# Transformer block with attention and a three-layer MLP on each side

A Trainium2 kernel in raw Bass, and a series of changes to it. Each change is traced through the code, then its result is given.

The builder lays the steps in one list, `work`, and each engine then walks that list in order and emits its own part. `numbers.lay` gives each PSUM fill a bank, its `mm_done`, `act_done` and `dve_done` counts, and the counts of the bank's last reader. During attention the PE computes scores in banks 0-3, sums values in banks 4-5, and between them lays pairs of fills in banks 6 and 7. `pe_pair` feeds the two banks of a pair from the two 64-row halves of the array and swaps halves midway, with the semaphore `halves` ordering the swap. ScalarE takes the exponentials, VectorE evacuates the fills, and SP moves keys, queries, results and blocks.

## The inputs

The reference program's inputs, by name, type and shape:

~~~text
L0_attn_x: float32 [2, 2048, 256]
L0_attn_wq: float32 [16, 256, 16]
L0_attn_bq: float32 [16, 1, 16]
L0_attn_wk: float32 [16, 256, 16]
L0_attn_bk: float32 [16, 1, 16]
L0_attn_wv: float32 [16, 256, 16]
L0_attn_bv: float32 [16, 1, 16]
L0_attn_wo: float32 [256, 256]
L0_attn_bo: float32 [256]
L0_ffn_k0: bool [512, 1024]
L0_ffn_k1: bool [1024, 1024]
L0_ffn_k2: bool [1024, 256]
L0_ffn_s0: float32 []
L0_ffn_s1: float32 []
L0_ffn_s2: float32 []
~~~

## The kernel

This version passes the check below. Parts that the changes do not touch are left out, as marked.

~~~python
import math
from contextlib import ExitStack
from dataclasses import dataclass, replace
import concourse.bass as bass
from concourse import mybir
F32 = mybir.dt.float32
F16 = mybir.dt.float16
BF16 = mybir.dt.bfloat16
U8 = mybir.dt.uint8
U16 = mybir.dt.uint16
I32 = mybir.dt.int32
ACT = mybir.ActivationFunctionType
ALU = mybir.AluOpType
AX = mybir.AxisListType
P = 128
BANK = 512
EPS = 1e-5
@dataclass
class Step:
    kind: str
    u: int = 0
    m: int = 0
# ... lines 23 to 37 left out
    def last(self):
        return self.hi == self.n
FILLS = {
# ... lines 41 to 52 left out
    def __init__(self):
        self.mm = self.act = self.dve = self.turn = 0
        self.held = [(0, 0)] * 8
    def lay(self, s, ring):
        n, helped, alone = FILLS[s.kind]
        s.lo, s.hi, s.n = 0, n, n
        s.bank = ring[self.turn % len(ring)]
        self.turn += 1
        s.free_act, s.free_dve = self.held[s.bank]
        add_act, add_dve = helped if s.on_act else alone
        self.mm, self.act, self.dve = self.mm + 1, self.act + add_act, self.dve + add_dve
        s.mm, s.act, s.dve, s.hi_dve = self.mm, self.act, self.dve, self.dve - 1
        self.held[s.bank] = (self.act if add_act else 0, self.dve if add_dve else 0)
def build(nc, x, wq, bq, wk, bk, wv, bv, wo_t, bo, k0, k1, k2, s0, s1, s2, out):
# ... lines 67 to 83 left out
    SAFE_SCORE = 60.0
    score_scale = float(hd) ** -0.5
    SAFE_NORMS = 0.98 * SAFE_SCORE * 2.0 / score_scale
    QK_SCALE = 1024.0
    RING = 4
    PROBS = 16
    GROUP = 4
    STEP_BANKS = 2 * GROUP
# ... lines 92 to 95 left out
    O_ZEROED = 1
    SCORES = [0, 1, 2, 3]
    O_BANKS = [4, 5]
    SHARED = [6, 7]
    def projections(u):
        return [Step("qk", u, n) for n in range(2 * kd)] + [Step("v", u, m) for m in range(2)]
    def norm_turn(kind, u):
        steps = [Step("norm", u, kind), Step("xn", u, kind)]
        if kind == 1 or u:
            steps += [Step("split", u, kind), Step("flip", u, kind)]
        return steps
    def turns(kind, u):
        return [Step(kind, u, k) for k in range(kd)]
    def from_attention(u):
        return ([Step("fetch", u, half) for half in range(kd)],
                [Step("heads", u, c) for c in range(kd * tpb)], [Step("out", u, m) for m in range(2)])
# ... lines 112 to 165 left out
    WHOLE = [in_turn[(i - sum(ahead_of_attention)) % len(in_turn)] for i in range(len(in_turn))]
# ... lines 167 to 169 left out
    def lay(s, ring, on_act):
        s.on_act = on_act
        if s.kind in FILLS:
            numbers.lay(s, ring)
        find[s.kind, s.u, s.m] = s
        work.append(s)
    while not (side[0].kind == "l2" and side[0].u == qblocks + 1):
        lay(side.pop(0), WHOLE, True)
    GAP = {"l1": 4, "l2": 4, "l3": 8, "qk": 1, "v": 2, "out": 2}
    o_left = numbers.held[O_BANKS[1]]
    LONG = {"norm": 1.0, "xn": 0.3, "split": 0.4, "flip": 1.0, "merge": 0.4, "heads": 0.26, "peak": 0.3}
    waiting, held, moves, loaded_in_parts = [], [], [], []
    def lay_idle(n):
        while side and side[0].kind not in GAP:
# ... lines 184 to 195 left out
    def lay_fetch():
        s = held.pop(0)
        lay(s, SHARED, False)
        before = sum(f.kind == "part" for f in moves)
        moves[before:before] = [Step("part", s.u, s.m, lo=part) for part in range(2 * FETCH_PARTS)]
    def lay_move(after):
        s = moves.pop(0)
        s.after = after
        work.append(s)
    def lay_long(most):
        def unfetched(s):
            return s.kind == "heads" and any(
                f.kind != "load" and (f.u, f.m) <= (s.u, s.m // tpb) for f in held + moves)
        while waiting and LONG[waiting[0].kind] <= most and not unfetched(waiting[0]):
            most -= LONG[waiting[0].kind]
            lay(waiting.pop(0), SHARED, False)
    def lay_pair(slots, narrow=False):
        s, t = side[0], side[1]
        if not s.n:
# ... lines 215 to 225 left out
    KEY_PARTS = 4
    GROUP_SCORES = group_steps * STEP_BANKS // 2
    KEY_TURNS = [5 * k // 2 for k in range(2 * (KEY_PARTS + 1))]
    MOVE_TURNS = [turn + 1 for turn in KEY_TURNS] + [25, 27, 29, 31]
    FETCH_PARTS = 2
    scores_left = [numbers.held[bank] for bank in SCORES]
    def lay_score(no, narrow=False):
        n, pair = divmod(no, STEP_BANKS // 2)
        if pair == 0:
            work.append(Step("att", n))
        if no % GROUP_SCORES in KEY_TURNS and no // GROUP_SCORES + 1 < groups:
            work.append(Step("keys", no // GROUP_SCORES + 1, KEY_TURNS.index(no % GROUP_SCORES)))
        elif no % GROUP_SCORES in MOVE_TURNS and moves:
            lay_move(no)
        work.append(Step("score", n, pair, narrow=narrow))
    def lay_values(tile):
        work.append(Step("values", tile // 2, tile % 2))
    def lay_turn(n):
        lay_idle(n)
        if side[0].kind != "l2":
            lay_long(math.inf)
        else:
            lay_long(1.0)
    def lay_column():
        if side[0].kind in ("sq", "range"):
            lay(side.pop(0), SHARED, False)
    lay_score(0)
    lay_score(1)
    lay_turn(0)
    lay_pair(5)
    lay_score(2)
    lay_pair(5)
    lay_score(3)
    lay_pair(6)
    def lay_one_step(n):
        lay_turn(n)
        gap = GAP[side[0].kind]
        for pair in range(2):
            lay_pair(gap, True)
            lay_score(4 * n + pair, True)
        for tile in range(2):
            lay_values(2 * (n - 1) + tile)
            lay_score(4 * n + 2 + tile, True)
    def lay_two_steps(n):
        lay_turn(n)
        gap, narrow = GAP[side[0].kind], side[0].kind != "l3"
        for pair in range(4):
            lay_pair(gap, narrow)
            lay_score(4 * n + pair, narrow)
        if side[0].kind == "l2" and side[0].n:
            lay_long(1.0)
        for tile in range(4):
            lay_values(2 * (n - 1) + tile)
            if tile == 2:
                lay_column()
            if n + 1 < att_steps:
                lay_score(4 * n + 4 + tile, True)
    for n in range(1, att_steps, 2):
        if side[0].kind == "l1" and n + 1 < att_steps:
            lay_one_step(n)
            lay_one_step(n + 1)
        else:
            lay_two_steps(n)
        if (n + 1) % group_steps == 0 and n + 1 < att_steps:
            work.append(Step("o", n // group_steps))
        if n == group_steps * (groups // 2) - 7:
            assert ("v", blocks - 1, 1) in find
    work.append(Step("o", groups - 1))
    while held:
        lay_fetch()
    while moves:
        lay_move(0)
    lay_long(math.inf)
    if side[0].n:
        lay_pair(2 * side[0].n - side[0].hi)
    work.append(Step("att_end"))
    tail_at = len(work)
    TAIL = SCORES + SHARED + O_BANKS[1:]
    numbers.turn = 0
    numbers.held[O_BANKS[1]] = (0, 0)
    while side:
        s = side.pop(0)
        lay(s, TAIL, True)
# ... lines 309 to 315 left out
            lay(Step("load", redo + i), WHOLE, True)
    for i in range(blocks):
        u = redo + i
        for s in norm_turn(1, u) + [Step("merge", u)] + [Step("gqk", u, n) for n in range(2 * kd)] + [
                Step("v", u, 0), Step("v", u, 1)]:
            lay(s, WHOLE, True)
        lay(Step("load", u + RING - 1), WHOLE, True)
    again_b = len(work)
    done_inputs = (numbers.mm, numbers.act, numbers.dve)
    redo_out = redo + blocks
    for i in range(blocks):
        u = redo_out + i
        fetch, divide, project = from_attention(u)
        for s in fetch + divide + project + norm_turn(2, u) + [Step("l1", u, m) for m in range(kh)] + [
                Step("l2", u, m) for m in range(kh)] + [Step("l3", u, t) for t in range(tpb // per_bank)]:
            lay(s, WHOLE, True)
        if u + RING - 1 < redo_out + blocks:
            lay(Step("load", u + RING - 1), WHOLE, True)
    def block_of(u):
        return u % blocks
    changes_before, changes = {}, 0
    for s in work:
        if s.mate and s.last():
            changes_before[s.mm] = changes
            changes += 4 if s.kind == "l3" else 2
    norm_no, place, read_before, last_read = {}, {}, {}, find["l1", 0, kh - 1].mm
    for s in work:
        if s.kind == "norm":
            norm_no[s.u, s.m] = len(norm_no)
            place[s.u, s.m] = 0 if s.m == 1 or s.u == 0 else 1
            if place[s.u, s.m]:
                read_before[s.u], last_read = last_read, find["l1", s.u, kh - 1].mm
    flip_no = {(s.u, s.m): no for no, s in enumerate(s for s in work if s.kind == "flip")}
    merge_no = {u: no for no, u in enumerate(s.u for s in work if s.kind == "merge")}
    splits_before, squares_read, splits, last_qk = {}, {}, 0, None
    for s in work:
        if s.kind == "split":
            squares_read[s.u, s.m] = find["sq", last_qk, 0].mm if last_qk is not None else 0
            splits += 1
        elif s.kind == "qk" and s.last() and s.m >= 2:
            splits_before[s.u, s.m], last_qk = splits, s.u
    stores, last_norm = {}, {}
    for s in work:
        if s.kind == "l3":
            stores[s.u] = 1
        if s.kind == "norm":
            last_norm[s.u] = norm_no[s.u, s.m]
    def stores_until(u):
        return 32 * sum(stores.get(v, 0) for v in range(u % RING, u + 1, RING))
    with ExitStack() as ctx:
        def sb(name, shape, dt):
            return ctx.enter_context(nc.sbuf_tensor(name, shape, dt))
        def sem(name):
            return ctx.enter_context(nc.semaphore(name))
        pe, dve, act, pool, sp = nc.tensor, nc.vector, nc.scalar, nc.gpsimd, nc.sync
        psum = ctx.enter_context(nc.psum_tensor("psum", [P, 8, BANK], F32))
# ... lines 372 to 422 left out
        def internal(name, shape, dt):
            return nc.dram_tensor(name, shape, dt, kind="Internal").ap()
# ... lines 425 to 434 left out
        k0_in = [sem(f"k0_in{k}") for k in range(kd)]
        k1_in = [sem(f"k1_in{n}") for n in range(kh // 2)]
        scal_in, factors, k2_in, weights_in = (sem(n) for n in ("scal_in", "factors", "k2_in", "weights_in"))
        piece_out = [sem(f"piece_out{n}") for n in range(2 * kd)]
        staged = [sem(f"staged{n}") for n in range(2)]
        o_out = [sem(f"o_out{n}") for n in range(2)]
        att_in = [sem(f"att_in{n}") for n in range(kd)]
        consts, scal_done, table_seed, table_ready = (
            sem(n) for n in ("consts", "scal_done", "table_seed", "table_ready"))
        w0_done, w1_act, w1_dve, w2_done, qk_scaled = (
            sem(n) for n in ("w0_done", "w1_act", "w1_dve", "w2_done", "qk_scaled"))
        mm_done, act_done, dve_done = sem("mm_done"), sem("act_done"), sem("dve_done")
        ln, ln_x, split, flipped, merged, squared, peaked, bo_added, halves = (
            sem(n) for n in ("ln", "ln_x", "split", "flipped", "merged", "squared", "peaked", "bo_added", "halves"))
        qk_sem, exp_sem, pv_sem = sem("qk"), sem("exp"), sem("pv")
        o_half, o_copied, den_inv, att_ready = sem("o_half"), sem("o_copied"), sem("den_inv"), sem("att_ready")
        g_zero, g_in, g_pe, g_max, g_mout, g_mrow, g_exp, g_pv, g_o = (
            sem(n) for n in ("g_zero", "g_in", "g_pe", "g_max", "g_mout", "g_mrow", "g_exp", "g_pv", "g_o"))
        g_out = [sem(f"g_out{n}") for n in range(2)]
        CONSTS = 6
        IDENT = 3
        FACTOR0, SCALARS = 4, 10
        WEIGHTS_IN = 16 * 10
        LN_STEPS = 2 * tpb + 13
        STAGE = 16 * 2 * (KEY_PARTS + 1)
        O_MOVE = 16 * 2 * GROUP
        x_tiles = x.rearrange("b s d -> (b s) d").rearrange("(t p) d -> p t d", p=P)
        x1_tiles = x1_dram.rearrange("(t p) d -> p t d", p=P)
        out_tiles = out.rearrange("b s d -> (b s) d").rearrange("(t p) d -> p t d", p=P)
        out_factor = scal[:, 15:16]
        def pieces_out(m, n):
            return 16 * n * (2 - m % 2)
        def wait_hi(engine, s):
            if s.on_act:
                engine.wait_ge(act_done, s.act)
            else:
                engine.wait_ge(dve_done, s.hi_dve)
        def x_loads(u):
            return sum(tpb if v in loaded_in_parts else 1 for v in range(u % RING, u + 1, RING) if v)
        def load_x(u):
            i = block_of(u)
            ts = slice(i * tpb, (i + 1) * tpb)
            sp.dma_start(x_sb[:, u % RING], (x_tiles if u < blocks else x1_tiles)[:, ts, :]).then_inc(x_in[u % RING], 16)
        def load_x_part(u, t):
            i = block_of(u)
            sp.dma_start(x_sb[:, u % RING, t, :], (x_tiles if u < blocks else x1_tiles)[:, i * tpb + t, :]
                         ).then_inc(x_in[u % RING], 16)
        def load_x0(queue, t):
            queue.dma_start(x_sb[:, 0, t, :], x_tiles[:, t, :]).then_inc(x0_in[t], 16)
        def act_loads():
            for t in range(1, tpb, 2):
                load_x0(act, t)
            for k in range(kd):
                act.dma_start(k0_raw[:, k::kd, :], k0.rearrange("(h k p) n -> p k h n", p=P, k=kd)[:, k]
                              ).then_inc(k0_in[k], 16)
        def sp_loads():
            for t in range(0, tpb, 2):
                load_x0(sp, t)
            for n, s in enumerate((s0, s1, s2)):
                sp.dma_start(scal[0:1, n:n + 1], s).then_inc(scal_in, 16)
            sp.wait_ge(x0_in[tpb - 1], 16)
            for n in range(kh // 2):
                sp.dma_start(k1_raw[:, 2 * n:2 * n + 2, :], k1.rearrange("(k p) n -> p k n", p=P)[:, 2 * n:2 * n + 2, :]
                             ).then_inc(k1_in[n], 16)
            sp.dma_start(k2_raw, k2.rearrange("(k p) n -> p k n", p=P)).then_inc(k2_in, 16)
            for dst, src in ((wq_sb, wq), (wk_sb, wk), (wv_sb, wv), (wo_sb, wo_t)):
                sp.dma_start(dst[:], src.rearrange("(k p) n -> p k n", p=P)).then_inc(weights_in, 16)
            for dst, src in ((bq_sb, bq), (bk_sb, bk)):
                for k in range(kd):
                    sp.dma_start(dst[:, k:k + 1], src[k * hpt:(k + 1) * hpt].rearrange("h a e -> (h e) a")
                                 ).then_inc(weights_in, 16)
            sp.dma_start(bv_sb[:], bv.rearrange("h a e -> a (h e)").broadcast_to((P, dim))).then_inc(weights_in, 16)
            sp.dma_start(bo_sb[:], bo.rearrange("(a n) -> a n", a=1).broadcast_to((P, dim))).then_inc(weights_in, 16)
            for u in range(1, RING - 1):
                load_x(u)
        def pool_constants():
# ... lines 511 to 524 left out
            pool.wait_ge(w1_dve, kh // 2)
            pool.tensor_scalar(w2[:], k2_raw, 2.0, -1.0, ALU.mult, ALU.add).then_inc(w2_done, 1)
            pool.wait_ge(weights_in, WEIGHTS_IN)
            for w in (wq_sb, wk_sb, bq_sb, bk_sb):
# ... lines 529 to 548 left out
        def dve_w0(m):
            cols = slice(*((0, hidden // 4), (hidden // 4, hidden // 2), (hidden // 2, hidden))[m])
            for k in range(kd):
                dve.wait_ge(k0_in[k], 16)
                dve.tensor_tensor(w0[:, k, cols], k0_raw[:, k, cols], k0_raw[:, kd + k, cols], ALU.subtract
                                  ).then_inc(w0_done, 1)
        def dve_w1():
            dve.wait_ge(scal_done, SCALARS)
            for k in range(1, kh, 2):
                dve.wait_ge(k1_in[k // 2], 16)
                dve.tensor_scalar(w1[:, k, :], k1_raw[:, k, :], scal[:, 13:14], scal[:, 14:15], ALU.mult, ALU.add
                                  ).then_inc(w1_dve, 1)
        def act_w1():
            act.wait_ge(scal_done, SCALARS)
            for k in range(0, kh, 2):
                act.wait_ge(k1_in[k // 2], 16)
                act.activation(w1[:, k, :], k1_raw[:, k, :], ACT.Identity, scale=scal[:, 13:14], bias=scal[:, 14:15]
                               ).then_inc(w1_act, 1)
        def pe_steps(steps):
            for s in steps:
# ... lines 569 to 574 left out
                elif s.kind == "att_end":
                    pe.wait_ge(exp_sem, exp_no(STEP_BANKS * att_steps - 1))
                elif s.mate:
                    pe_pair(s)
# ... lines 579 to 584 left out
        def pe_warm_up(n):
            for _ in range(n):
                pe.matmul(psum[:, find["turn_x", 0, 0].bank, 0:P], ident[:], ident[:], start=True, stop=True)
        def pe_factors():
            pe.wait_ge(consts, IDENT)
            pe_warm_up(8)
            pe.wait_ge(scal_in, 16 * 3)
            pe.matmul(psum[:, find["turn_x", 0, 1].bank, 0:3], ident[0:1, 0:1].broadcast_to((1, P)), scal[0:1, 0:3], start=True, stop=True
                      ).then_inc(factors, 1)
        def act_factors():
            act.wait_ge(factors, 1)
            act.activation(scal[:, 0:3], psum[:, find["turn_x", 0, 1].bank, 0:3], ACT.Copy).then_inc(factors, 1)
        def pe_turn_first():
            pe_warm_up(6)
            pe.wait_ge(factors, 2)
            for t in range(tpb):
                pe.wait_ge(ln_x, t + 1)
                for k in range(kd):
                    mm = pe.transpose(psum[:, find["turn_x", 0, k].bank, t * P:(t + 1) * P], xn[:, 0, t, k * P:(k + 1) * P],
                                      ident[:])
                    if t == tpb - 1:
                        mm.then_inc(mm_done, 1)
        def pe_fill(s):
            u, m, bank = s.u, s.m, s.bank
# ... lines 609 to 615 left out
            for j in range(s.lo, s.hi):
# ... lines 617 to 631 left out
                elif s.kind == "l2":
                    half, k = divmod(j, kh)
                    if m == 0 and half == 0:
                        wait_hi(pe, find["l1", u, k])
                        if u == 0 and k % 2 == 0:
                            pe.wait_ge(w1_act, k // 2 + 1)
                        if u == 0 and k % 2 == 1:
                            pe.wait_ge(w1_dve, k // 2 + 1)
                    if m == 0 and half == 1:
                        pe.wait_ge(dve_done, find["l1", u, k].dve)
                    mm = pe.matmul(psum[:, bank, :], w1[:, k, m * P:(m + 1) * P], (h0_hi, h0_lo)[half][:, k, :],
                                   start=(j == 0), stop=(j == s.n - 1))
                elif s.kind == "l3":
                    t, jj = divmod(j, 2 * kh)
                    half, k = divmod(jj, kh)
                    if m == 0 and t == 0 and half == 0:
                        wait_hi(pe, find["l2", u, k])
                        if u == 0:
                            pe.wait_ge(w2_done, 1)
                    if m == 0 and t == 0 and half == 1:
                        pe.wait_ge(dve_done, find["l2", u, k].dve)
                    tile = m * per_bank + t
                    mm = pe.matmul(psum[:, bank, t * dim:(t + 1) * dim], (h1_hi, h1_lo)[half][:, k, tile * P:(tile + 1) * P],
# ... lines 655 to 674 left out
                elif s.kind == "range":
                    pe.wait_ge(peaked, 1)
                    mm = pe.transpose(psum[0:1, bank, 0:P], peak[:], ident[:])
            if s.last():
                mm.then_inc(mm_done, 1)
        def out_no(u):
            return u - blocks if u < redo else u - redo_out + blocks
        def ready_after(u, m):
            return 2 * tpb * out_no(u) + tpb + per_bank * (m + 1)
        def columns_of(narrow):
            width = P // 4 if narrow else P
            return [slice(c, c + width) for c in range(0, P, width)]
        def pe_pair(s):
            u, n = s.u, s.mate.n
            if s.lo == 0:
                for bank in (s, s.mate):
                    if bank.free_act:
                        pe.wait_ge(act_done, bank.free_act)
                    if bank.free_dve:
                        pe.wait_ge(dve_done, bank.free_dve)
            length = n // 2 if s.kind == "l3" else n
            for i in range(s.lo, s.hi):
                part, turned = (i // (2 * length), i // length % 2) if s.kind == "l3" else (0, i // length)
                j = i % length
                if turned and j == 0:
                    pe.wait_ge(halves, changes_before[s.mm] + 2 * (part + 1))
                term, k = divmod(j, length // 2) if s.kind in ("l1", "l2", "l3") else (0, j)
                column = part
                if s.kind in ("v", "out"):
                    column, k = divmod(j, kd)
                if not turned:
                    if s.kind == "l1" and s.m == 0 and i == 0:
                        pe.wait_ge(flipped, 16 * (flip_no[u, 0 if u < blocks else 2] + 1))
                    elif s.kind == "l2" and s.m == 0 or s.kind == "l3" and part == 0:
                        before = find["l1" if s.kind == "l2" else "l2", u, k]
                        if term == 0:
                            wait_hi(pe, before)
                        else:
                            pe.wait_ge(dve_done, before.dve)
                    elif s.kind == "qk" and s.m == 0 and i == 0:
                        pe.wait_ge(merged, 2 * (merge_no[u] + 1))
                        pe.wait_ge(qk_scaled, 4)
                    elif s.kind == "out" and i == 0:
                        pe.wait_ge(att_ready, ready_after(u, 1))
                for bank, first in ((s, 0), (s.mate, 1)):
                    r, m = (first + turned + part) % 2, bank.m
                    rows, cols = slice(64 * r, 64 * r + 64), slice(m * P, (m + 1) * P)
                    wide = slice(0, BANK)
                    if s.kind == "l1":
                        w, a = w0[rows, k, cols], xt[rows, term, k, :]
                    elif s.kind == "l2":
                        w, a = w1[rows, k, cols], (h0_hi, h0_lo)[term][rows, k, :]
                    elif s.kind == "qk":
                        w, a = (wq_sb, wk_sb)[m % 2][rows, k, m // 2 * P:(m // 2 + 1) * P], at[rows, k, :]
                    else:
                        tile = m * per_bank + column
                        src, wide_w = {"l3": ((h1_hi, h1_lo)[term], w2), "v": (at, wv_sb), "out": (att_t, wo_sb)}[s.kind]
                        wide = slice(column * dim, (column + 1) * dim)
                        w, a = src[rows, k, tile * P:(tile + 1) * P], wide_w[rows, k, :]
                    for c in columns_of(s.narrow):
                        mm = pe.matmul(psum[c, bank.bank, wide], w[:, c], a,
                                       start=(turned == 0 and j == 0), stop=(turned == 1 and j == length - 1))
                    if i == 2 * n - 1:
                        mm.then_inc(mm_done, 1)
                    elif not turned and j == length - 1:
                        mm.then_inc(halves, 1)
        def pe_scores(n, pair, narrow):
            g, tp = divmod(n, group_steps)
            t = 2 * tp + pair // 2
            slot = g % 2 * 2 + pair % 2
            h = STEP_BANKS * n + 2 * pair
            if h < len(SCORES):
                for act_left, dve_left in scores_left[h:h + 2]:
                    pe.wait_ge(act_done, act_left)
                    pe.wait_ge(dve_done, dve_left)
            else:
                pe.wait_ge(exp_sem, exp_no(h + 1 - len(SCORES)))
            for r in range(2):
                rows = slice(64 * r, 64 * r + 64)
                for c in columns_of(narrow):
                    mm = pe.matmul(psum[c, SCORES[(h + r) % len(SCORES)], :], k_st[rows, slot, t * P:(t + 1) * P][:, c],
                                   q_st[rows, slot, :], start=True, stop=True)
            mm.then_inc(qk_sem, 1)
        def pe_values(n, tile):
            g, tp = divmod(n, group_steps)
            b, g4 = g // (qblocks * block_groups), g % block_groups
            t = 2 * tp + tile
            if n == 0 and tile == 0:
                pe.wait_ge(act_done, o_left[0])
                pe.wait_ge(dve_done, o_left[1])
# ... lines 765 to 777 left out
        def pe_attention(n):
            if n % group_steps == 0:
                g = n // group_steps
                pe.wait_ge(staged[g % 2], STAGE * (g // 2 + 1))
        def act_steps(steps):
            for s in steps:
# ... lines 784 to 790 left out
                elif s.kind == "turn_x":
                    act.wait_ge(mm_done, s.mm)
                    act.wait_ge(scal_done, FACTOR0)
                    act.activation(xt[:, 0, m, :], psum[:, bank, :], ACT.Identity, scale=scal[:, 12:13]).then_inc(act_done, 1)
                elif s.kind in ("l1", "l2"):
                    hi = (h0_hi if s.kind == "l1" else h1_hi)[:, m, :]
                    act.wait_ge(mm_done, s.mm)
                    act.activation(hi, psum[:, bank, :], ACT.Relu).then_inc(act_done, 1)
                elif s.kind == "qk":
                    act.wait_ge(qk_scaled, 4)
                    act.wait_ge(mm_done, s.mm)
                    if u:
                        act.wait_ge(piece_out[m], pieces_out(m, u))
                    bias = (bq_sb, bk_sb)[m % 2][:, m // 2:m // 2 + 1]
                    act.activation(piece[:, m, 0, :], psum[:, bank, :], ACT.Identity, bias=bias).then_inc(act_done, 1)
                elif s.kind == "gqk":
                    act.wait_ge(mm_done, s.mm)
                    if u > redo:
                        act.wait_ge(piece_out[m], pieces_out(m, blocks) + 16 * (u - redo))
# ... lines 810 to 813 left out
        def exp_no(h):
            return h // 2 + 1
        def act_exps(h):
            act.wait_ge(qk_sem, h // 2 + 1)
            if h >= PROBS:
                act.wait_ge(pv_sem, (h - PROBS) // GROUP + 1)
            bank, to = SCORES[h % len(SCORES)], h % PROBS
            act.activation(prob[:, to:to + 2, :], psum[:, bank:bank + 2, :], ACT.Exp,
                           scale=score_scale / QK_SCALE ** 2).then_inc(exp_sem, 1)
        def dve_steps(steps):
            for s in steps:
# ... lines 825 to 849 left out
                elif s.kind in ("l1", "l2"):
# ... lines 851 to 853 left out
                    else:
                        dve.wait_ge(mm_done, s.mm)
                        dve.tensor_scalar(hi[:, m, :], psum[:, bank, :], 0.0, None, ALU.max).then_inc(dve_done, 1)
                        dve.wait_ge(dve_done, s.hi_dve)
                    dve.scalar_tensor_tensor(lo[:, m, :], psum[:, bank, :], 0.0, hi[:, m, :], ALU.max, ALU.subtract
                                             ).then_inc(dve_done, 1)
                elif s.kind == "l3":
                    xs = x_sb[:, u % RING, m * per_bank:(m + 1) * per_bank, :].rearrange("p a b -> p (a b)")
                    dve.wait_ge(mm_done, s.mm)
                    dve.scalar_tensor_tensor(xs, psum[:, bank, :], out_factor, xs, ALU.mult, ALU.add).then_inc(dve_done, 1)
                elif s.kind == "qk":
# ... lines 865 to 868 left out
                    else:
                        dve.wait_ge(mm_done, s.mm)
                        dve.wait_ge(piece_out[m], pieces_out(m, u))
                        dve.tensor_scalar(piece[:, m, 0, :], psum[:, bank, :], bias, None, ALU.add).then_inc(dve_done, 1)
# ... lines 873 to 875 left out
                elif s.kind == "sq":
                    dve.wait_ge(mm_done, s.mm)
                    dve.reduce_max(norms[:, u:u + 1], psum[:, bank, :], AX.X).then_inc(dve_done, 1)
                elif s.kind == "v":
                    dve.wait_ge(mm_done, s.mm)
                    for t in range(per_bank):
                        dve.tensor_tensor(v_sb[:, block_of(u) * tpb + m * per_bank + t, :, 0:hd],
                                          psum[:, bank, t * dim:(t + 1) * dim].rearrange("p (h e) -> p h e", e=hd),
                                          bv_sb[:].rearrange("p (h e) -> p h e", e=hd), ALU.add).then_inc(dve_done, 1)
                elif s.kind == "out":
                    xs = x_sb[:, u % RING, m * per_bank:(m + 1) * per_bank, :].rearrange("p a b -> p (a b)")
                    dve.wait_ge(bo_added, out_no(u) + 1)
                    dve.wait_ge(mm_done, s.mm)
                    dve.tensor_tensor(xs, psum[:, bank, :], xs, ALU.add).then_inc(dve_done, 1)
                elif s.kind == "range":
                    dve_range(s)
        def dve_norm(s):
# ... lines 893 to 896 left out
            elif s.m == 1 and u < blocks:
                dve.wait_ge(dve_done, find["l3", u, 1].dve)
            elif u:
                dve.wait_ge(x_in[u % RING], 16 * x_loads(u))
# ... lines 901 to 928 left out
        def dve_xn(s):
            u, n = s.u, norm_no[s.u, s.m]
            dve.wait_ge(ln, LN_STEPS * (n + 1) - 1)
            if place[u, s.m]:
                dve.wait_ge(mm_done, read_before[u])
            elif u and merge_no[u]:
                dve.wait_ge(merged, 2 * merge_no[u])
            elif s.m == 1:
                dve.wait_ge(mm_done, find["turn_x", 0, kd - 1].mm)
            for t in range(tpb):
                dve.tensor_scalar(xn[:, place[u, s.m], t, :], x_sb[:, u % RING, t, :], moment[:, n % 2, t, 0:1],
                                  rstd[:, n % 2, t:t + 1], ALU.subtract, ALU.mult).then_inc(ln_x, 1)
        def dve_split(s):
            no = flip_no[s.u, s.m]
            dve.wait_ge(ln_x, tpb * (norm_no[s.u, s.m] + 1))
            if no:
                dve.wait_ge(flipped, 16 * no)
            if squares_read[s.u, s.m]:
                dve.wait_ge(mm_done, squares_read[s.u, s.m])
            if s.m == 1:
                for w in range(2):
                    dve.tensor_copy(xs[:, w].bitcast(U16), row_words[:, w]).then_inc(split, 1)
            else:
                rows = xn[:, 1].rearrange("p t (k d) -> p k t d", k=kd)
                dve.tensor_copy(xs[:, 0], rows).then_inc(split, 1)
                dve.wait_ge(split, 2 * no + 1)
                dve.tensor_tensor(xs[:, 1], rows, xs[:, 0], ALU.subtract).then_inc(split, 1)
        def dve_merge(s):
            no = merge_no[s.u]
            dve.wait_ge(flipped, 16 * (flip_no[s.u, 1] + 1))
            if no:
                before = s.u - 1 if s.u != redo else blocks - 1
                dve.wait_ge(mm_done, find["v", before, 1].mm)
            for w in range(2):
                dve.tensor_copy(at_words[:, w], turned[:, w]).then_inc(merged, 1)
        def dve_heads(s):
            half, c = divmod(s.m, tpb)
            no = out_no(s.u)
            cols = slice(c * P, (c + 1) * P)
            dve.wait_ge(att_in[half], 16 * 2 * FETCH_PARTS * (no + 1))
            dve.reciprocal(den_t[:, half, cols], den_t[:, half, cols]).then_inc(den_inv, 1)
            dve.wait_ge(den_inv, 2 * tpb * no + s.m + 1)
            dve.tensor_tensor(att_t[:, half, cols], att_t[:, half, cols], den_t[:, half, cols], ALU.mult
                              ).then_inc(att_ready, 1)
        def dve_o(g):
            dve.wait_ge(pv_sem, key_tiles * (g + 1))
            if g >= 2:
                dve.wait_ge(o_out[g % 2], O_MOVE * (g // 2))
            dve.tensor_copy(o_sb[:, g % 2, :], psum[:, O_BANKS[0], :]).then_inc(o_half, 1)
            dve.wait_ge(o_half, g + 1)
            dve.tensor_tensor(o_sb[:, g % 2, :], psum[:, O_BANKS[1], :], o_sb[:, g % 2, :], ALU.add).then_inc(o_copied, 1)
        def dve_peak():
            dve.wait_ge(dve_done, find["sq", blocks - 1, 0].dve)
            dve.reduce_max(peak[:], norms[:], AX.X).then_inc(peaked, 1)
        def dve_range(s):
            row = square[0:1].rearrange("p s c -> p (s c)").bitcast(F32)[:, 0:P]
            both = row.rearrange("p (a q h) -> p a q h", a=kd, q=2)
            dve.wait_ge(mm_done, s.mm)
            dve.tensor_copy(row, psum[0:1, s.bank, 0:P]).then_inc(dve_done, 1)
            dve.wait_ge(dve_done, s.dve - 4)
# ... lines 989 to 996 left out
        def squares(m):
            return square[:, m, :] if m < 2 else xs[:, 0].bitcast(BF16).rearrange("p k t d -> p k (t d)")[:, m - 2, :]
        def pool_steps(steps):
            for s in steps:
                u, m = s.u, s.m
                if s.kind == "qk" and s.last():
# ... lines 1003 to 1005 left out
                    elif u:
                        pool.wait_ge(mm_done, find["sq", u - 1, 0].mm)
                    pool.tensor_tensor(squares(m), piece[:, m, 0, :], piece[:, m, 0, :], ALU.mult
                                       ).then_inc(squared, 1)
                elif s.kind == "fetch" and m == 0:
                    pool.wait_ge(x_in[u % RING], 16 * x_loads(u))
                    pool.tensor_tensor(x_sb[:, u % RING], x_sb[:, u % RING],
                                       bo_sb[:].unsqueeze(1).broadcast_to((P, tpb, dim)), ALU.add).then_inc(bo_added, 1)
        def sp_steps(steps):
            for s in steps:
# ... lines 1016 to 1062 left out
                elif s.kind == "l3":
                    ts = slice(block_of(u) * tpb + m * per_bank, block_of(u) * tpb + (m + 1) * per_bank)
                    sp.wait_ge(dve_done, s.dve)
                    sp.dma_start((x1_tiles if u < blocks else out_tiles)[:, ts, :],
                                 x_sb[:, u % RING, m * per_bank:(m + 1) * per_bank, :]).then_inc(x_out[u % RING], 16)
        def sp_free_x(u):
            old = u - RING
            if old >= 0:
                if stores_until(old):
                    sp.wait_ge(x_out[old % RING], stores_until(old))
                sp.wait_ge(ln_x, tpb * (last_norm[old] + 1))
            if u >= blocks:
                i = block_of(u)
                sp.wait_ge(x_out[i % RING], stores_until(i))
        def sp_keys(g, no):
            b, g4 = g // (qblocks * block_groups), g % block_groups
            qb = g // block_groups
# ... lines 1080 to 1082 left out
            if g and GROUP_SCORES * (g - 1) + KEY_TURNS[no]:
                sp.wait_ge(qk_sem, GROUP_SCORES * (g - 1) + KEY_TURNS[no])
            keys = slice(b * seq, (b + 1) * seq)
            queries = slice(qb * BANK, (qb + 1) * BANK)
# ... lines 1087 to 1089 left out
            if part < KEY_PARTS:
                rows = 4 * hd // KEY_PARTS
                k_rows = k_dram[dims, :, keys].rearrange("d c t -> (d c) t")[part * rows:(part + 1) * rows, :]
                sp.dma_start(k_st[2 * rows * part:2 * rows * (part + 1), slot, :],
                             k_rows.unsqueeze(1).broadcast_to((rows, 2, seq))).then_inc(staged[g % 2], 16)
            else:
                sp.dma_start(q_st[:, slot, :], q_dram[dims, :, :, queries].rearrange("d k c t -> (d k c) t")
                             ).then_inc(staged[g % 2], 16)
        def sp_o(g):
            qb, g4 = divmod(g, block_groups)
            cols = slice(qb * BANK, (qb + 1) * BANK)
            sp.wait_ge(o_copied, O_ZEROED + g + 1)
            for j in range(GROUP):
                h = GROUP * g4 + j
                sp.dma_start(att_dram[h * hd:(h + 1) * hd, cols], o_sb[32 * j:32 * j + hd, g % 2, :]
                             ).then_inc(o_out[g % 2], 16)
                sp.dma_start(den_dram[h:h + 1, cols], o_sb[32 * j + hd:32 * j + va, g % 2, :]).then_inc(o_out[g % 2], 16)
        def sp_fetch(u, half):
            i, no = block_of(u), out_no(u)
            if u < redo:
                g = i * block_groups + 2 * half
                for n in range(2):
                    sp.wait_ge(o_out[n], O_MOVE * (g // 2 + 1))
            else:
                for n in range(2):
                    sp.wait_ge(g_out[n], 16 * heads * qblocks * batches)
            if no:
                before = find["out", u - 1 if u != redo_out else redo - 1, 1]
                sp.wait_ge(mm_done, before.mm)
        def sp_fetch_part(u, half, part):
            i, hs = block_of(u), P // hd // FETCH_PARTS
            cols = slice(i * BANK, (i + 1) * BANK)
            rows = slice(part // 2 * hs * hd, (part // 2 + 1) * hs * hd)
            row = half * P + part // 2 * hs * hd
            if part % 2 == 0:
                sp.dma_start(att_t[rows, half, :], att_dram[row:row + hs * hd, cols]).then_inc(att_in[half], 16)
            else:
                sp.dma_start(den_t[rows, half, :], den_dram[row // hd:row // hd + hs, cols].unsqueeze(1).broadcast_to(
                    (hs, hd, BANK))).then_inc(att_in[half], 16)
# ... lines 1129 to 1136 left out
        G_IN = 16 * 2
        G_PE = key_tiles + 1 + key_tiles * qblocks
        G_MAX = key_tiles + 1
        def g_piece(m):
            return prob[:, m, :]
        def sp_maxima():
            for n, (b, h) in enumerate(all_heads):
                keys, hrows = slice(b * seq, (b + 1) * seq), slice(h * hd, (h + 1) * hd)
                if n == 0:
                    for m in range(2 * kd):
                        sp.wait_ge(piece_out[m], pieces_out(m, blocks) + 16 * blocks)
                    sp.wait_ge(mm_done, done_inputs[0])
                else:
                    sp.wait_ge(g_pe, G_PE * n)
# ... lines 1151 to 1156 left out
                for qb in range(qblocks):
                    cols = slice(b * seq + qb * BANK, b * seq + (qb + 1) * BANK)
                    sp.wait_ge(g_o, n * qblocks + qb + 1)
                    sp.dma_start(att_dram[hrows, cols], go[0:hd, qb % 2, :]).then_inc(g_out[qb % 2], 16)
                    sp.dma_start(den_dram[h:h + 1, cols], go[hd:va, qb % 2, :]).then_inc(g_out[qb % 2], 16)
        def pe_maxima():
# ... lines 1163 to 1189 left out
        def pe_maxima_values(n, b, h, qb, t):
            e = (n * qblocks + qb) * key_tiles + t
            pe.wait_ge(g_exp, e + 1)
            if t == 0 and n * qblocks + qb >= 2:
                pe.wait_ge(g_o, n * qblocks + qb - 1)
            pe.matmul(psum[0:va, 4 + qb % 2, :], v_sb[:, b * key_tiles + t, h, :], gp[:, e % 4, :],
                      start=(t == 0), stop=(t == key_tiles - 1)).then_inc(g_pv, 1)
        def act_maxima():
            for n in range(len(all_heads)):
                for qb in range(qblocks):
                    for t in range(key_tiles):
                        e = (n * qblocks + qb) * key_tiles + t
                        act.wait_ge(g_pe, G_PE * n + key_tiles + 1 + qb * key_tiles + t + 1)
                        if e >= 4:
                            act.wait_ge(g_pv, e - 3)
                        act.activation(gp[:, e % 4, :], psum[:, t % 2, :], ACT.Exp,
                                       scale=score_scale / QK_SCALE ** 2).then_inc(g_exp, 1)
# ... lines 1207 to 1282 left out
def kernel(**inputs):
# ... lines 1284 to 1286 left out
    def features_first(w):
        return np.ascontiguousarray(np.asarray(w).transpose(1, 0, 2)).reshape(w.shape[1], -1)
# ... lines 1289 to 1300 left out
    args = [nc.dram_tensor(n, v.shape, mybir.dt.from_np(v.dtype), kind="ExternalInput").ap()
            for n, v in arrays.items()]
    shape = a["attn_x"].shape
    result = nc.dram_tensor("out_y", shape, F32, kind="ExternalOutput").ap()
# ... lines 1305 to 1308 left out
~~~

## The check

Each version is built for the chip and then run in the instruction-level simulator with its race detector on. The run must end, and the outputs must be finite and agree with the reference within bounds. A version can fail by a data race (a PSUM bank conflict among them), a semaphore race, a deadlock, NaN or inf, wrong values, a read of memory that it has not written, or a refusal by the build. The simulator fills memory that was never written with NaN and refuses most reads of bytes that still belong to an earlier tile.

## Change 1, to the kernel above

This one passes the check and is taken as given; a later change starts from it.

~~~diff
--- before.py
+++ after.py
@@ -281,7 +281,7 @@
             if n + 1 < att_steps:
                 lay_score(4 * n + 4 + tile, True)
     for n in range(1, att_steps, 2):
-        if side[0].kind == "l1" and n + 1 < att_steps:
+        if side[0].kind in ("l1", "qk", "v", "out") and n + 1 < att_steps:
             lay_one_step(n)
             lay_one_step(n + 1)
         else:
~~~

## Change 2, to the kernel above

This one passes the check and is taken as given; some later changes start from it.

~~~diff
--- before.py
+++ after.py
@@ -702,6 +702,11 @@
                 column = part
                 if s.kind in ("v", "out"):
                     column, k = divmod(j, kd)
+                spans, ends, first_change = [slice(0, BANK)], j == length - 1, j == 0
+                if s.kind in ("l1", "qk") and (turned and j == 0 or not turned and j == length - 1):
+                    spans = [slice(0, BANK // 2), slice(BANK // 2, BANK)]
+                elif s.kind in ("v", "out"):
+                    ends, first_change = k == kd - 1, k == 0
                 if not turned:
                     if s.kind == "l1" and s.m == 0 and i == 0:
                         pe.wait_ge(flipped, 16 * (flip_no[u, 0 if u < blocks else 2] + 1))
~~~

## Change 3, on top of change 2

~~~diff
--- before.py
+++ after.py
@@ -337,7 +337,7 @@
     for s in work:
         if s.mate and s.last():
             changes_before[s.mm] = changes
-            changes += 4 if s.kind == "l3" else 2
+            changes += 2 if s.kind == "l2" else 4
     norm_no, place, read_before, last_read = {}, {}, {}, find["l1", 0, kh - 1].mm
     for s in work:
         if s.kind == "norm":
@@ -696,8 +696,6 @@
             for i in range(s.lo, s.hi):
                 part, turned = (i // (2 * length), i // length % 2) if s.kind == "l3" else (0, i // length)
                 j = i % length
-                if turned and j == 0:
-                    pe.wait_ge(halves, changes_before[s.mm] + 2 * (part + 1))
                 term, k = divmod(j, length // 2) if s.kind in ("l1", "l2", "l3") else (0, j)
                 column = part
                 if s.kind in ("v", "out"):
@@ -721,28 +719,31 @@
                         pe.wait_ge(qk_scaled, 4)
                     elif s.kind == "out" and i == 0:
                         pe.wait_ge(att_ready, ready_after(u, 1))
-                for bank, first in ((s, 0), (s.mate, 1)):
-                    r, m = (first + turned + part) % 2, bank.m
-                    rows, cols = slice(64 * r, 64 * r + 64), slice(m * P, (m + 1) * P)
-                    wide = slice(0, BANK)
-                    if s.kind == "l1":
-                        w, a = w0[rows, k, cols], xt[rows, term, k, :]
-                    elif s.kind == "l2":
-                        w, a = w1[rows, k, cols], (h0_hi, h0_lo)[term][rows, k, :]
-                    elif s.kind == "qk":
-                        w, a = (wq_sb, wk_sb)[m % 2][rows, k, m // 2 * P:(m // 2 + 1) * P], at[rows, k, :]
-                    else:
-                        tile = m * per_bank + column
-                        src, wide_w = {"l3": ((h1_hi, h1_lo)[term], w2), "v": (at, wv_sb), "out": (att_t, wo_sb)}[s.kind]
-                        wide = slice(column * dim, (column + 1) * dim)
-                        w, a = src[rows, k, tile * P:(tile + 1) * P], wide_w[rows, k, :]
-                    for c in columns_of(s.narrow):
-                        mm = pe.matmul(psum[c, bank.bank, wide], w[:, c], a,
-                                       start=(turned == 0 and j == 0), stop=(turned == 1 and j == length - 1))
-                    if i == 2 * n - 1:
-                        mm.then_inc(mm_done, 1)
-                    elif not turned and j == length - 1:
-                        mm.then_inc(halves, 1)
+                for no, span in enumerate(spans):
+                    if turned and first_change:
+                        pe.wait_ge(halves, changes_before[s.mm] + 2 * (column + no + 1))
+                    for bank, first in ((s, 0), (s.mate, 1)):
+                        r, m = (first + turned + part) % 2, bank.m
+                        rows, cols = slice(64 * r, 64 * r + 64), slice(m * P, (m + 1) * P)
+                        wide = span
+                        if s.kind == "l1":
+                            w, a = w0[rows, k, cols], xt[rows, term, k, span]
+                        elif s.kind == "l2":
+                            w, a = w1[rows, k, cols], (h0_hi, h0_lo)[term][rows, k, :]
+                        elif s.kind == "qk":
+                            w, a = (wq_sb, wk_sb)[m % 2][rows, k, m // 2 * P:(m // 2 + 1) * P], at[rows, k, span]
+                        else:
+                            tile = m * per_bank + column
+                            src, wide_w = {"l3": ((h1_hi, h1_lo)[term], w2), "v": (at, wv_sb), "out": (att_t, wo_sb)}[s.kind]
+                            wide = slice(column * dim, (column + 1) * dim)
+                            w, a = src[rows, k, tile * P:(tile + 1) * P], wide_w[rows, k, :]
+                        for c in columns_of(s.narrow):
+                            mm = pe.matmul(psum[c, bank.bank, wide], w[:, c], a,
+                                           start=(turned == 0 and j == 0), stop=(turned == 1 and j == length - 1))
+                        if i == 2 * n - 1:
+                            mm.then_inc(mm_done, 1)
+                        elif not turned and ends:
+                            mm.then_inc(halves, 1)
         def pe_scores(n, pair, narrow):
             g, tp = divmod(n, group_steps)
             t = 2 * tp + pair // 2
~~~

The change splits the turnover between row halves by column span, with a `halves` wait and increments for each span. Two things are to be checked: whether the `halves` increments of each kind equal what `changes` adds and each wait expects, and whether matmuls from the two row halves stay safely ordered within one `psum` bank when a wait covers only one span.

At the last unturned `j`, an `l1` or `qk` pair visits two `spans` in two banks, which makes 4 increments. `v` and `out` make 2 at `k == kd - 1` of each of two columns, `l3` makes 2 per `part`, and `l2` makes 2 in all. `changes += 2 if s.kind == "l2" else 4` adds the same totals, and the waits step through them by `2 * (column + no + 1)`. The counts agree.

In a `qk` pair, bank `s` takes columns 0-255 and then 256-511 from rows 0-63 of `at`. The next slot is turned, so `r` is 1. Its span 0 waits for the base plus 2, which covers only the earlier span 0. Between them stands `lay_score(4 * n + 1, narrow)`, which waits for the exponentials of score 4n - 1, issued before the pair.

The Trainium skill (PSUM) bars different row tiles from one bank and quadrant at once, and disjoint columns do not help. Rows 64-127 writing columns 0-255 race with rows 0-63 writing columns 256-511. `v` and `out` repeat this by column, but `projections` lists `qk` first.

Verdict: it fails with a data race.

Result: the version failed with a data race.

~~~text
PsumBankConflict: PSUM bank conflict (core 0): PE WRITE(psum) and the earlier PE WRITE(psum) both use PSUM bank 6, partitions 0-31, and nothing orders them: the earlier instruction is PE instruction #3160 and engine PE is only synchronized with PE instructions through #3159. PSUM collision: two Tensor Engine matmuls from different row tiles (stationary operands at SBUF partitions 0 and 64, tiling mode 64x32) write the same PSUM bank quadrant (partitions 0-31 and 0-31) without ordering. The PE array runs different row tiles of one tiling mode concurrently; on trn2 this is NRT error 1004 (PSUM_COLLISION) at 4 or more fp32 columns per matmul and silently wrong sums at 1-2 columns. Order the two with a semaphore wait, or put them on different banks. (neuron-cc's scheduler fences such pairs, in a pass concourse does not run; Tile serializes the accesses to each PSUM bank.)
[cut]
~~~

## Change 4, on top of change 2

~~~diff
--- before.py
+++ after.py
@@ -265,6 +265,8 @@
             lay_score(4 * n + pair, True)
         for tile in range(2):
             lay_values(2 * (n - 1) + tile)
+            if tile == 1:
+                lay_column()
             lay_score(4 * n + 2 + tile, True)
     def lay_two_steps(n):
         lay_turn(n)
@@ -281,7 +283,7 @@
             if n + 1 < att_steps:
                 lay_score(4 * n + 4 + tile, True)
     for n in range(1, att_steps, 2):
-        if side[0].kind == "l1" and n + 1 < att_steps:
+        if side[0].kind in ("l1", "qk", "v", "out") and n + 1 < att_steps:
             lay_one_step(n)
             lay_one_step(n + 1)
         else:
~~~

The change sends `qk`, `v` and `out` pairs through `lay_one_step` and adds a `lay_column` call before that function's last score. Two things are to be checked: whether a `sq` or `range` step laid there gets a `SHARED` bank whose earlier reader it waits for, and whether the last `v` step is in `find` by the assertion on `blocks - 1`.

`lay_column` acts only when `side[0].kind` is `sq` or `range`. A started pair stays at `side[0]` until `hi` reaches `2 * n`, so the call never cuts into one. The step goes through `lay(side.pop(0), SHARED, False)`, where `numbers.lay` takes `ring[self.turn % len(ring)]` and copies `self.held[s.bank]` into `s.free_act, s.free_dve`. Fills leave `side` from its head, and scores and values are appended to `work` without `lay`. A `sq` therefore keeps its place between the same two pairs, with the same bank and the same reader counts. Its own `reduce_max` raises `dve_done`, and `pe.wait_ge(dve_done, bank.free_dve)` holds the next pair on that bank. Each reader is waited for.

For the assertion, `lay_column` uses no pair slot. Two calls of `lay_one_step` make 2 + 2 calls of `lay_pair` with gap 1 for `qk` and 2 for `v` and `out`, equal to the 4 calls of `lay_two_steps`. A 4-slot `qk` pair and an 8-slot `v` pair each still fill one loop turn. The last `v` step is laid in the same turn, so `find` holds it.

Verdict: it passes the check.

Result: the version passed the check.

## Change 5, on top of change 2

~~~diff
--- before.py
+++ after.py
@@ -281,7 +281,7 @@
             if n + 1 < att_steps:
                 lay_score(4 * n + 4 + tile, True)
     for n in range(1, att_steps, 2):
-        if side[0].kind == "l1" and n + 1 < att_steps:
+        if side[0].kind in ("l1", "qk", "v", "out") and n + 1 < att_steps:
             lay_one_step(n)
             lay_one_step(n + 1)
         else:
@@ -337,7 +337,7 @@
     for s in work:
         if s.mate and s.last():
             changes_before[s.mm] = changes
-            changes += 4 if s.kind == "l3" else 2
+            changes += 2 if s.kind == "l2" else 4
     norm_no, place, read_before, last_read = {}, {}, {}, find["l1", 0, kh - 1].mm
     for s in work:
         if s.kind == "norm":
@@ -696,8 +696,6 @@
             for i in range(s.lo, s.hi):
                 part, turned = (i // (2 * length), i // length % 2) if s.kind == "l3" else (0, i // length)
                 j = i % length
-                if turned and j == 0:
-                    pe.wait_ge(halves, changes_before[s.mm] + 2 * (part + 1))
                 term, k = divmod(j, length // 2) if s.kind in ("l1", "l2", "l3") else (0, j)
                 column = part
                 if s.kind in ("v", "out"):
@@ -721,28 +719,31 @@
                         pe.wait_ge(qk_scaled, 4)
                     elif s.kind == "out" and i == 0:
                         pe.wait_ge(att_ready, ready_after(u, 1))
-                for bank, first in ((s, 0), (s.mate, 1)):
-                    r, m = (first + turned + part) % 2, bank.m
-                    rows, cols = slice(64 * r, 64 * r + 64), slice(m * P, (m + 1) * P)
-                    wide = slice(0, BANK)
-                    if s.kind == "l1":
-                        w, a = w0[rows, k, cols], xt[rows, term, k, :]
-                    elif s.kind == "l2":
-                        w, a = w1[rows, k, cols], (h0_hi, h0_lo)[term][rows, k, :]
-                    elif s.kind == "qk":
-                        w, a = (wq_sb, wk_sb)[m % 2][rows, k, m // 2 * P:(m // 2 + 1) * P], at[rows, k, :]
-                    else:
-                        tile = m * per_bank + column
-                        src, wide_w = {"l3": ((h1_hi, h1_lo)[term], w2), "v": (at, wv_sb), "out": (att_t, wo_sb)}[s.kind]
-                        wide = slice(column * dim, (column + 1) * dim)
-                        w, a = src[rows, k, tile * P:(tile + 1) * P], wide_w[rows, k, :]
-                    for c in columns_of(s.narrow):
-                        mm = pe.matmul(psum[c, bank.bank, wide], w[:, c], a,
-                                       start=(turned == 0 and j == 0), stop=(turned == 1 and j == length - 1))
-                    if i == 2 * n - 1:
-                        mm.then_inc(mm_done, 1)
-                    elif not turned and j == length - 1:
-                        mm.then_inc(halves, 1)
+                for no, span in enumerate(spans):
+                    if turned and first_change:
+                        pe.wait_ge(halves, changes_before[s.mm] + 2 * (column + no + 1))
+                    for bank, first in ((s, 0), (s.mate, 1)):
+                        r, m = (first + turned + part) % 2, bank.m
+                        rows, cols = slice(64 * r, 64 * r + 64), slice(m * P, (m + 1) * P)
+                        wide = span
+                        if s.kind == "l1":
+                            w, a = w0[rows, k, cols], xt[rows, term, k, span]
+                        elif s.kind == "l2":
+                            w, a = w1[rows, k, cols], (h0_hi, h0_lo)[term][rows, k, :]
+                        elif s.kind == "qk":
+                            w, a = (wq_sb, wk_sb)[m % 2][rows, k, m // 2 * P:(m // 2 + 1) * P], at[rows, k, span]
+                        else:
+                            tile = m * per_bank + column
+                            src, wide_w = {"l3": ((h1_hi, h1_lo)[term], w2), "v": (at, wv_sb), "out": (att_t, wo_sb)}[s.kind]
+                            wide = slice(column * dim, (column + 1) * dim)
+                            w, a = src[rows, k, tile * P:(tile + 1) * P], wide_w[rows, k, :]
+                        for c in columns_of(s.narrow):
+                            mm = pe.matmul(psum[c, bank.bank, wide], w[:, c], a,
+                                           start=(turned == 0 and j == 0), stop=(turned == 1 and j == length - 1))
+                        if i == 2 * n - 1:
+                            mm.then_inc(mm_done, 1)
+                        elif not turned and ends:
+                            mm.then_inc(halves, 1)
         def pe_scores(n, pair, narrow):
             g, tp = divmod(n, group_steps)
             t = 2 * tp + pair // 2
~~~

The change lays `qk`, `v` and `out` pairs through `lay_one_step` and makes `pe_pair` wait on and signal `halves` per column span. Two things are to be checked: whether matmuls from both row halves stay safely ordered in each `psum` bank under the per-span waits, and whether each `sq` and `range` step leaves `side` before `lay_one_step` reads `GAP`.

A `qk`, `v` or `out` pair now ends its unturned half with the second `lay_pair` of one `lay_one_step`. `lay_score(4 * n + 3, True)`, laid before the next call, waits for the exponentials of score 4n + 1, which was issued after that half. Matmuls complete in program order, so those pairs are ordered.

An `l1` pair has 4 unturned slots at gap 4, so the first `lay_pair` ends that half and the second begins turned. Only `lay_score(4 * n, True)` stands between, and it waits for score 4n - 2, older than the pair. The first turned span waits on `halves` for the base plus 2, which covers only columns 0-255. Matmuls from rows 0-63 of `xt` into columns 256-511 of bank `s` may still run while rows 64-127 write columns 0-255. Two row tiles may not write one bank and quadrant at once.

A `sq` or `range` head is cleared by `while side and side[0].kind not in GAP:` before `GAP` is read, so that place holds. The `l1` pair races in its `SHARED` bank.

Verdict: it fails with a data race.

Result: the version failed with a data race.

~~~text
PsumBankConflict: PSUM bank conflict (core 0): PE WRITE(psum) and the earlier PE WRITE(psum) both use PSUM bank 7, partitions 0-31, and nothing orders them: the earlier instruction is PE instruction #3620 and engine PE is only synchronized with PE instructions through #3619. PSUM collision: two Tensor Engine matmuls from different row tiles (stationary operands at SBUF partitions 0 and 64, tiling mode 64x32) write the same PSUM bank quadrant (partitions 0-31 and 0-31) without ordering. The PE array runs different row tiles of one tiling mode concurrently; on trn2 this is NRT error 1004 (PSUM_COLLISION) at 4 or more fp32 columns per matmul and silently wrong sums at 1-2 columns. Order the two with a semaphore wait, or put them on different banks. (neuron-cc's scheduler fences such pairs, in a pass concourse does not run; Tile serializes the accesses to each PSUM bank.)
[cut]
~~~

## Change 6, on top of change 2

~~~diff
--- before.py
+++ after.py
@@ -696,8 +696,6 @@
             for i in range(s.lo, s.hi):
                 part, turned = (i // (2 * length), i // length % 2) if s.kind == "l3" else (0, i // length)
                 j = i % length
-                if turned and j == 0:
-                    pe.wait_ge(halves, changes_before[s.mm] + 2 * (part + 1))
                 term, k = divmod(j, length // 2) if s.kind in ("l1", "l2", "l3") else (0, j)
                 column = part
                 if s.kind in ("v", "out"):
~~~

The change removes from `pe_pair` the wait on `halves` that stood before the turned half of each pair. Two things are to be checked: whether matmuls from the two row halves that accumulate into one `psum` bank are ordered without that wait, and whether the increments still made on `halves` are needed by no other wait.

`r, m = (first + turned + part) % 2, bank.m` picks the row half. In part 0 of an `l3` pair, bank `s` is written from rows 0-63 while unturned and from rows 64-127 once turned, in the same columns. At gap 8 the 16 unturned slots take two `lay_pair` calls. Between them and the first turned slot stands only `lay_score(4 * n + 1, narrow)`, which waits for score 4n - 1, issued before the pair. The waits on `before` stand under `if not turned:`. The Trainium skill (TensorE) lets tiles in different row groups run concurrently, so rows 64-127 with `h1_hi` can write the bank while rows 0-63 with `h1_lo` still write it. That is a collision.

Earlier `l2` pairs escape. The first turns from whole to narrow tiles, another tiling mode. Later ones turn between two `lay_two_steps` calls, where score 4n + 5 waits for score 4n + 3, issued after the unturned half.

On `halves`, the printed code has no other wait, so the remaining increments only count up. The missing order in the `l3` bank is a data race.

Verdict: it fails with a data race.

Result: the version failed with a data race.

~~~text
PsumBankConflict: PSUM bank conflict (core 0): PE WRITE(psum) and the earlier PE WRITE(psum) both use PSUM bank 6, partitions 0-31, and nothing orders them: the earlier instruction is PE instruction #2896 and engine PE is only synchronized with PE instructions through #2863. PSUM collision: two Tensor Engine matmuls from different row tiles (stationary operands at SBUF partitions 0 and 64, tiling mode 64x128) write the same PSUM bank quadrant (partitions 0-127 and 0-127) without ordering. The PE array runs different row tiles of one tiling mode concurrently; on trn2 this is NRT error 1004 (PSUM_COLLISION) at 4 or more fp32 columns per matmul and silently wrong sums at 1-2 columns. Order the two with a semaphore wait, or put them on different banks. (neuron-cc's scheduler fences such pairs, in a pass concourse does not run; Tile serializes the accesses to each PSUM bank.)
[cut]
~~~

## Change 7, on top of change 1

~~~diff
--- before.py
+++ after.py
@@ -265,6 +265,8 @@
             lay_score(4 * n + pair, True)
         for tile in range(2):
             lay_values(2 * (n - 1) + tile)
+            if tile == 1:
+                lay_column()
             lay_score(4 * n + 2 + tile, True)
     def lay_two_steps(n):
         lay_turn(n)
~~~

The change adds a `lay_column` call to `lay_one_step`, between the second values tile and the last score. Two things are to be checked: whether the `sq` wait in `dve_split`, taken from `squares_read`, can always be met with `sq` laid at this point, and whether the `SHARED` bank given to that step is waited for until its earlier reader is done.

`squares_read` is computed from the finished `work`: a `split` waits for the `sq` of `last_qk`, the last `qk` block laid before it. In `lay_one_step`, a split enters only through `lay_turn`, at the start of the call. After `if tile == 1:` the call adds just `lay_score(4 * n + 2 + tile, True)`. Otherwise the `sq` would stay in `side` until the loop of `lay_idle`, which runs ahead of `lay_long` in the next `lay_turn`. The step thus moves ahead of one score and, at a group's end, an `o` step, but past no split. That score reads `k_st` and `q_st` and an `o` step reads banks 4 and 5, while Pool makes the squares from `piece`, so `sq` needs nothing from them. The wait can be met.

`lay(side.pop(0), SHARED, False)` sets `s.bank` from `self.turn` and `s.free_act, s.free_dve` from `self.held[s.bank]`. A score never calls `lay`, so the bank and both thresholds are equal on either side of it. A started pair is itself `side[0]`, so none is interrupted. The `reduce_max` count goes into `held`, and `pe_pair` waits for it as `bank.free_dve`. The bank stays guarded before and after.

Verdict: it passes the check.

Result: the version passed the check.

## Change 8, to the kernel above

~~~diff
--- before.py
+++ after.py
@@ -456,7 +456,7 @@
         FACTOR0, SCALARS = 4, 10
         WEIGHTS_IN = 16 * 10
         LN_STEPS = 2 * tpb + 13
-        STAGE = 16 * 2 * (KEY_PARTS + 1)
+        STAGE = 16 * 2 * 2
         O_MOVE = 16 * 2 * GROUP
         x_tiles = x.rearrange("b s d -> (b s) d").rearrange("(t p) d -> p t d", p=P)
         x1_tiles = x1_dram.rearrange("(t p) d -> p t d", p=P)
@@ -470,7 +470,7 @@
             else:
                 engine.wait_ge(dve_done, s.hi_dve)
         def x_loads(u):
-            return sum(tpb if v in loaded_in_parts else 1 for v in range(u % RING, u + 1, RING) if v)
+            return u // RING + 1 - (u % RING == 0)
         def load_x(u):
             i = block_of(u)
             ts = slice(i * tpb, (i + 1) * tpb)
~~~

The change sets `STAGE` to a fixed 64 and has `x_loads` count one load per use of a ring slot. Two things are to be checked: whether the `x_loads` count covers every increment that `load_x` and `load_x_part` make on `x_in`, and whether the `staged` threshold in `pe_attention` is reached only once all of a group's `k_st` and `q_st` transfers have landed.

`load_x` raises `x_in[u % RING]` by 16 once per block, while `load_x_part` raises it by 16 for each of `tpb` tiles. The new `x_loads` counts one load per use of a slot, so once a block is loaded in parts, `16 * x_loads(u)` is short of the increments made. That is a fault, but `loaded_in_parts` starts empty just before the attention steps are laid. The first score's wait on `staged` stands earlier in `work`.

`KEY_TURNS` has 2 * (4 + 1) = 10 entries, and `sp_keys` issues one transfer per entry, each adding 16 to `staged[g % 2]`. A group therefore brings 160. `pe_attention` waits for `STAGE * (g // 2 + 1)`, now 64 for group 0, the worth of four transfers. The Trainium skill (DMA) says that transfers post their increments from independent engines and do not complete in issue order, so different sets of the ten can supply that 64. The wait can then pass while parts of `k_st` or `q_st` are still in flight, and `pe_scores` reads them. Group 2 waits for 128, which group 0's 160 already exceeds. The `staged` wait is a semaphore race.

Verdict: it fails with a semaphore race.

Result: the version failed with a semaphore race.

~~~text
SemaphoreRace: PE (I-1832) waits for semaphore $126 staged0 >= 64, which can be met by SP (I-36481) (incremented it to 16), SP (I-36482) (incremented it to 32), SP (I-36483) (incremented it to 48), SP (I-36484) (incremented it to 64) and also by SP (I-36487) (incremented it to 112), SP (I-36488) (incremented it to 128), SP (I-36489) (incremented it to 144), SP (I-36490) (incremented it to 160): on hardware the wait may pass after either.
~~~
